# A change to a kernel

A Trainium2 kernel in raw Bass. Each change is traced through the code before it is run; then its result is given, and at the end why.

## The inputs

The reference program's inputs, by name, type and shape:

~~~text
x: float32 [50000, 256]
src: int32 [25000]
dst: int32 [25000]
edge_attr_256: float32 [25000, 256]
edge_attr_64: float32 [25000, 64]
L0_gnn_W1: float32 [256, 256]
L0_gnn_b1: float32 [256]
L0_gnn_gamma: float32 [256]
L0_gnn_beta: float32 [256]
L0_gnn_W2: float32 [256, 256]
L0_gnn_b2: float32 [256]
L0_gnn_eps: float32 [1]
L1_gnn_u: float32 [64, 128]
L1_gnn_W1: float32 [448, 512]
L1_gnn_b1: float32 [512]
L1_gnn_W2: float32 [512, 256]
L1_gnn_b2: float32 [256]
L2_gnn_W: float32 [256, 256]
L2_gnn_attn_l: float32 [8, 32]
L2_gnn_attn_r: float32 [8, 32]
L3_gnn_W: float32 [256, 256]
L3_gnn_att_src: float32 [4, 64]
L3_gnn_att_dst: float32 [4, 64]
L3_gnn_bias: float32 [256]
~~~

## The kernel

This version passes the check below. Parts that the changes do not touch are left out, as marked.

~~~python
import concourse.bass as bass
from concourse import mybir
from contextlib import ExitStack
class Step:
    def __init__(self, s, b, n):
        self.s, self.b, self.n = s, b, n
    def plus(self, d):
        t = self.b + d
        return Step(self.s + d, t % 2, self.n + t // 2)
    def known(self):
        return isinstance(self.s, int)
def run_steps(eng, total, body, start=0, peel=2, tail=2):
    first, last = (start + peel + 1) // 2, (start + total - tail) // 2
# ... lines 14 to 22 left out
class Beat:
    def __init__(self, s, i, m, period):
        self.s, self.i, self.m, self.period = s, i, m, period
    def plus(self, d):
        t = self.i + d
        return Beat(self.s + d, t % self.period, self.m + t // self.period, self.period)
# ... lines 29 to 37 left out
    first, last = -(-(start + peel) // period), (start + total - tail) // period
# ... lines 39 to 45 left out
def wait(eng, sem, value):
    if not isinstance(value, int) or value > 0:
        eng.wait_ge(sem, value)
def gnn_program(nc, x, src, dst, ea256, ea64,
# ... lines 50 to 56 left out
    P = 128
    N, D = x.shape
    E, DE = ea64.shape
    HID = w1_1.shape[1]
    H2, H3 = al_2.shape[0], as_3.shape[0]
    FH = D // P
    KH = HID // P
    J = 4
    STEP = P * J
# ... lines 66 to 68 left out
    NS = -(-N // STEP)
    NLAST = (N - (NS - 1) * STEP) // J
    ES = -(-E // STEP)
    ELAST = (E - (ES - 1) * STEP) // J
    assert (NS - 1) * STEP + NLAST * J == N and (ES - 1) * STEP + ELAST * J == E
# ... lines 74 to 79 left out
    TW0 = D + DE + 4
# ... lines 81 to 88 left out
    h1_d = nc.dram_tensor("h1_d", [NS, P, FH, STEP], F32).ap()
# ... lines 90 to 94 left out
    def node_view(t, k, cols=slice(None), start=0):
        if k.known() and k.s - start == NS - 1:
            a = t[(NS - 1) * STEP:N, cols].rearrange("(p j) d -> p j d", j=J)
            return a, NLAST
        a = t[0:(NS - 1) * STEP, cols].rearrange("(s p j) d -> s p j d", p=P, j=J)
        return a[k.s - start, :, :, :], P
    def live(k, total):
        return not (k.known() and k.s >= total)
    ctx = ExitStack()
    with ctx:
# ... lines 105 to 108 left out
        ident = sb("ident", [P, P])
# ... lines 110 to 117 left out
        W1b = sb("W1b", [P, FH, HID])
        W1e = sb("W1e", [P, HID])
        W1u = sb("W1u", [P, HID])
        W2b = sb("W2b", [P, KH, D])
        Wg = {2: sb("Wg2", [P, FH, D + 2 * H2]), 3: sb("Wg3", [P, FH, D + 2 * H3])}
        colv = sb("colv", [P, 3, FH])
        b1col = sb("b1col", [P, KH])
        u0 = sb("u0", [P, 1])
        hbias = sb("hbias", [P, KH])
# ... lines 127 to 147 left out
        def take(shape, dt=F32, parts=P):
            n = 1
            for d in shape:
                n *= d
            n += n % 2
            a = arena[0:parts, cursor[0]:cursor[0] + n]
            cursor[0] += n
            assert cursor[0] <= ARENA, cursor[0]
            if dt != F32:
                a = a.bitcast(dt)
            if len(shape) > 1:
                names = "abcd"[:len(shape)]
                pat = " ".join(names)
                m = 1
                for d in shape:
                    m *= d
                a = a[:, 0:m].rearrange(f"p ({pat}) -> p {pat}", **{c: d for c, d in zip(names, shape)})
            return a
        def fresh():
            cursor[0] = 0
        psum = ctx.enter_context(nc.psum_tensor("psum", [P, 8, 512], F32))
# ... lines 169 to 186 left out
        same = take([2, J, J * P])
# ... lines 188 to 213 left out
        def p1_sync(sp):
            sp.wait_ge(q["pad"], 2)
            for I, a in ((srcI, src), (dstI, dst)):
                sp.dma_start(I[:, 0:ES - 1, :], a[0:(ES - 1) * STEP].rearrange("(s p j) -> p s j", p=P, j=J)).then_inc(q["idx"], 16)
                sp.dma_start(I[0:ELAST, ES - 1, :], a[(ES - 1) * STEP:E].rearrange("(p j) -> p j", j=J)).then_inc(q["idx"], 16)
# ... lines 219 to 228 left out
        def p1_act_loads(act):
            loads = [(W1a[:, :, :], w1_0.rearrange("(f p) d -> p f d", p=P)),
                     (W2a[:, :, :], w2_0.rearrange("(f p) d -> p f d", p=P)),
                     (W1b[:, :, :], w1_1[0:D, :].rearrange("(f p) d -> p f d", p=P)),
                     (W1e[0:DE, :], w1_1[D:D + DE, :]),
                     (W1e[DE:P, :], w1_1[D:D + DE, :]),
                     (W1u[:, :], w1_1[D + DE:D + DE + P, :]),
# ... lines 236 to 238 left out
                     (b2a[:, :], b2_0.rearrange("(a d) -> a d", a=1).to_broadcast([P, D])),
                     (b2b[:, :], b2_1.rearrange("(a d) -> a d", a=1).to_broadcast([P, D])),
                     (bias3[:, 0:D], bias_3.rearrange("(a d) -> a d", a=1).to_broadcast([P, D])),
                     (onepe[:, :], eps_0.rearrange("(a d) -> a d", a=1).to_broadcast([P, 1])),
# ... lines 243 to 246 left out
            for k in range(KH):
                loads.append((b1col[:, k:k + 1], b1_1[k * P:(k + 1) * P].rearrange("(p a) -> p a", a=1)))
            for L, vs in ((2, (al_2, ar_2)), (3, (as_3, ad_3))):
                for i, v in enumerate(vs):
                    loads.append((att[L][:, i, :], v.rearrange("h d -> (h d)").rearrange("(a n) -> a n", a=1).to_broadcast([P, D])))
# ... lines 252 to 265 left out
        ea_v = ea256[0:(ES - 1) * STEP, :].rearrange("(s p j) d -> s p j d", p=P, j=J)
        ef_v = ea64[0:(ES - 1) * STEP, :].rearrange("(s p j) d -> s p j d", p=P, j=J)
        def p1_scalar(act):
            def load(k):
                b = k.slot(NX)
                wait(act, q["csum"], J * (k.s - NX + 1))
                if k.known() and k.s == ES - 1:
                    act.dma_start(eat[0:ELAST, b, :, :], ea256[(ES - 1) * STEP:E, :].rearrange("(p j) d -> p j d", j=J)).then_inc(e1_ea[b], 16)
                    act.dma_start(msg[0:ELAST, b, :, D:D + DE], ea64[(ES - 1) * STEP:E, :].rearrange("(p j) d -> p j d", j=J)).then_inc(e1_ea[b], 16)
                else:
                    act.dma_start(eat[:, b, :, :], ea_v[k.s, :, :, :]).then_inc(e1_ea[b], 16)
                    act.dma_start(msg[:, b, :, D:D + DE], ef_v[k.s, :, :, :]).then_inc(e1_ea[b], 16)
# ... lines 278 to 281 left out
            def body(k):
                if live(k.plus(NX - 1), ES):
                    load(k.plus(NX - 1))
                for j in range(J):
# ... lines 286 to 288 left out
                    act.activation(comb[:, k.slot(NC), j, :], psum[:, 2 + j, 0:TW0], ACT.Copy).then_inc(q["comb"], 1)
            run_beats(act, ES, body, NC, peel=NC)
            for f in range(FH):
                act.wait_ge(q["wt"], f + 1)
                act.activation(Wg[3][:, f, 0:D], psum[:, 4 + f, 0:D], ACT.Copy).then_inc(s_c["wg3"], 1)
            act.wait_ge(q["wt"], FH + KH)
            for k in range(KH):
                act.activation(hbias[:, k:k + 1], psum[:, 6, k:k + 1], ACT.Identity, bias=b1col[:, k:k + 1]).then_inc(s_c["misc"], 1)
        def p1_gpsimd(pool):
# ... lines 298 to 308 left out
            pool.memset(ident[:, :], 0.0).then_inc(s_c["id"], 1)
            pool.memset(early[:, :], 1.0).then_inc(s_c["id"], 1)
            pool.wait_ge(s_c["id"], 3)
            pool.affine_select(out=ident[:, :], in_=ident[:, :], compare_op=ALU.not_equal, fill=1.0, base=0,
# ... lines 313 to 342 left out
        def p1_vector(v):
# ... lines 344 to 352 left out
            def body(k):
                b = k.slot(2)
                if live(k.plus(1), ES):
                    first(k.plus(1))
# ... lines 357 to 363 left out
                for j in range(J):
                    v.wait_ge(q["same"], J * k.s + j + 1)
                    v.tensor_tensor_reduce(out=junk[j], in0=same[:, b, j, 0:(j + 1) * P], in1=early[:, (J - 1 - j) * P:J * P], scale=1.0, scalar=0.0,
                                           op0=ALU.mult, op1=ALU.add, accum_out=cnt[:, j:j + 1]).then_inc(q["cnt"], 1)
                v.wait_ge(q["cnt"], J * (k.s + 1))
                v.wait_ge(q["far"], k.s + 1)
                v.scalar_tensor_tensor(out=fsd, in0=cnt, scalar=0.5, in1=far, op0=ALU.is_lt, op1=ALU.mult).then_inc(q["d"], 1)
# ... lines 371 to 375 left out
                v.tensor_tensor(out=msg[:, k.slot(NX), :, 0:D], in0=xg[:, k.slot(NX), :, :], in1=eat[:, k.slot(NX), :, :], op=ALU.mult).then_inc(q["msg"], 1)
# ... lines 377 to 390 left out
            starts = firF.rearrange("p (c h j) -> p c h j", h=1, j=J).to_broadcast([P, CS, H2, J])
            link(v.tensor_scalar(NEG[:, :, :, 1:J + 1], starts, -BIG, None, ALU.mult))
            link(v.tensor_scalar(KEEP[:, :, :, 1:J + 1], starts, -1.0, 1.0, ALU.mult, ALU.add))
            link(v.tensor_tensor(out=firF[:, 0:1], in0=dI[:, 0:1], in1=dpI, op=ALU.not_equal))
            link(v.scalar_tensor_tensor(out=firF, in0=dF, scalar=float(N), in1=firF, op0=ALU.is_lt, op1=ALU.mult))
            link(v.tensor_scalar(nodP, dI, 2, P - 1, ALU.logical_shift_right, ALU.bitwise_and))
            link(v.tensor_scalar(nodS, dI, 9, None, ALU.logical_shift_right))
            link(v.scalar_tensor_tensor(out=lastF, in0=nodP, scalar=float(NS * J - J), in1=dF, op0=ALU.mult, op1=ALU.add))
            link(v.scalar_tensor_tensor(out=lastF, in0=nodS, scalar=float(J - STEP), in1=lastF, op0=ALU.mult, op1=ALU.add))
            link(v.scalar_tensor_tensor(out=lastF, in0=lastF, scalar=float(P * NS * J), in1=firF, op0=ALU.subtract, op1=ALU.mult))
# ... lines 401 to 404 left out
            link(v.scalar_tensor_tensor(out=dnF, in0=dF, scalar=trash, in1=lastF, op0=ALU.subtract, op1=ALU.mult))
# ... lines 406 to 408 left out
            link(v.tensor_tensor(out=CT[:, :], in0=CT[:, :], in1=lower, op=ALU.mult))
            link(v.tensor_reduce(cnt[:, 0:1], CT[:, :], AXX, ALU.max))
            link(v.tensor_scalar(CT[:, :], CT[:, :], -1.0, BIG, ALU.add, ALU.mult))
            link(v.tensor_tensor(out=cnt[:, 1:2], in0=dF[:, 0:1], in1=dF[:, C - 1:C], op=ALU.not_equal))
            link(v.tensor_tensor(out=cnt[:, 1:2], in0=cnt[:, 1:2], in1=lastF[:, C - 1:C], op=ALU.max))
            link(v.tensor_tensor(out=cnt[:, 2:3], in0=cnt[:, 0:1], in1=cnt[:, 1:2], op=ALU.mult))
            link(v.scalar_tensor_tensor(out=cnt[:, 3:4], in0=dF[:, 0:1], scalar=trash, in1=cnt[:, 2:3], op0=ALU.subtract, op1=ALU.mult))
# ... lines 416 to 418 left out
            for L, H in ((2, H2), (3, H3)):
                for i in range(2):
                    for f in range(FH):
                        link(v.tensor_tensor(out=mulA[:, f, :], in0=Wg[L][:, f, 0:D], in1=att[L][:, i, :], op=ALU.mult))
# ... lines 423 to 426 left out
        def p1_tensor(pe):
            pe.wait_ge(s_c["id"], 8)
            def rows(k):
# ... lines 430 to 432 left out
                for j in range(J):
                    last = pe.matmul(psum[:, b, j * P:(j + 1) * P], srcF[:, b, j:j + 1].to_broadcast([P, P]), ident[:, :],
# ... lines 435 to 437 left out
            def body(k):
                if live(k.plus(1), ES):
                    rows(k.plus(1))
# ... lines 441 to 450 left out
            for f in range(FH):
                for g in range(FH):
                    last = pe.transpose(psum[:, 4 + f, g * P:(g + 1) * P], lda[:, g, f * P:(f + 1) * P], ident[:, :])
                last.then_inc(q["wt"], 1)
            for k in range(KH):
                pe.matmul(psum[:, 6, k:k + 1], W1u[:, k * P:(k + 1) * P], u0[:, :], start=True, stop=True).then_inc(q["wt"], 1)
            pe.wait_ge(s_c["prep"], 3)
            pe.matmul(psum[:, 7, 0:P], dF[:, C - 1:C].to_broadcast([P, P]), ident[:, :], start=True, stop=True).then_inc(q["row"], 1)
# ... lines 459 to 462 left out
        hT = take([2, FH, STEP])
        h1 = take([4, FH, STEP])
# ... lines 465 to 473 left out
        def p2_sync(sp):
# ... lines 475 to 478 left out
            def body(k):
# ... lines 480 to 485 left out
                if not (k.known() and k.s < 5):
                    store(k.plus(-5))
# ... lines 488 to 492 left out
        def p2_vector(v):
            r = p2
            def h(k):
# ... lines 496 to 499 left out
                v.scalar_tensor_tensor(out=p2h[:, k.slot(2), :, :], in0=p2x[:, b, :, :], scalar=onepe[:, 0:1], in1=p2a[:, b, :, :],
                                       op0=ALU.mult, op1=ALU.add).then_inc(r["h"], 1)
            h(beat(0, 4))
            h(beat(1, 4))
            def body(k):
                if live(k.plus(2), NS):
                    h(k.plus(2))
# ... lines 507 to 520 left out
            v.tensor_tensor(out=bnA[:, :], in0=tA[:, :, 0], in1=colv[:, 1, :], op=ALU.mult).then_inc(r["fin"], 1)
            v.wait_ge(r["fin"], FH + 2)
            v.tensor_tensor(out=bnB[:, :], in0=mvb[:, :, 0], in1=bnA[:, :], op=ALU.mult).then_inc(r["fin"], 1)
# ... lines 524 to 533 left out
            pool.wait_ge(p2["fin"], FH + 1)
            pool.tensor_tensor(out=tA[:, :, 0], in0=tA[:, :, 0], in1=expo[:, 0:FH], op=ALU.pow).then_inc(p2["sq"], 1)
        def p2_scalar(act):
            r = p2
            def evac(k):
                b = k.slot(2)
                act.wait_ge(r["tr"], k.s + 1)
                wait(act, r["mm"], FH * (k.s - 1))
                for f in range(FH):
                    act.activation(hT[:, b, f, :], psum[:, 2 * b + f, :], ACT.Copy).then_inc(r["hT"], 1)
            evac(beat(0, 4))
            def body(k):
                if live(k.plus(1), NS):
                    evac(k.plus(1))
                wait(act, n_w[k.slot(4)], 16 * k.turn(4))
                wait(act, r["st"], FH * (k.s - 3))
                for g in range(FH):
                    act.wait_ge(r["mm"], FH * k.s + g + 1)
                    act.activation(h1[:, k.slot(4), g, :], psum[:, 4 + 2 * k.slot(2) + g, :], ACT.Identity, bias=colv[:, 0, g:g + 1]).then_inc(r["h1"], 1)
            run_beats(act, NS, body, 4)
        def p2_tensor(pe):
            r = p2
            def tr(k):
                b = k.slot(2)
                pe.wait_ge(r["h"], k.s + 1)
                wait(pe, r["hT"], FH * (k.s - 1))
                for f in range(FH):
                    for j in range(J):
                        last = pe.transpose(psum[:, 2 * b + f, j * P:(j + 1) * P], p2h[:, b, j, f * P:(f + 1) * P], ident[:, :])
                last.then_inc(r["tr"], 1)
            tr(beat(0, 4))
            def body(k):
                b = k.slot(2)
                if live(k.plus(1), NS):
                    tr(k.plus(1))
                pe.wait_ge(r["hT"], FH * (k.s + 1))
                wait(pe, r["h1"], FH * (k.s - 1))
                for g in range(FH):
                    for f in range(FH):
                        last = pe.matmul(psum[:, 4 + 2 * b + g, :], W1a[:, f, g * P:(g + 1) * P], hT[:, b, f, :],
                                         start=(f == 0), stop=(f == FH - 1))
                    last.then_inc(r["mm"], 1)
            run_beats(pe, NS, body, 4)
        def linker(eng, sm, k, per_step):
            c = [0]
            def link(ins):
                c[0] += 1
                assert c[0] <= per_step
                ins.then_inc(sm, 1)
                eng.wait_ge(sm, k.s * per_step + c[0])
            return link
        class Norm:
            def __init__(self, sems):
                self.st = take([J, 6])
                self.mv = take([J, 2])
                self.ve = take([J])
                self.rs = take([J])
                self.hold = take([1])
                self.s = sems
            def stats(self, v, k, r):
                for j in range(J):
                    v.bn_stats(self.st[:, j, :], r[:, j, :]).then_inc(self.s["st"], 1)
                wait(v, self.s["ve"], k.s)
                v.wait_ge(self.s["st"], J * (k.s + 1))
                v.memset(self.hold, 0.0)
                for j in range(J):
                    v.bn_aggr(self.mv[:, j, :], self.st[:, j, :]).then_inc(self.s["mv"], 1)
            def rstd(self, pool, k):
                pool.wait_ge(self.s["mv"], J * (k.s + 1))
                pool.tensor_tensor(out=self.ve, in0=self.mv[:, :, 1], in1=lneps[:, :], op=ALU.add).then_inc(self.s["ve"], 1)
                wait(pool, self.s["y"], J * k.s)
                pool.wait_ge(self.s["ve"], k.s + 1)
                pool.tensor_tensor(out=self.rs, in0=self.ve, in1=expo[:, :], op=ALU.pow).then_inc(self.s["rs"], 1)
            def scale(self, v, k, r, y):
                v.wait_ge(self.s["rs"], k.s + 1)
                for j in range(J):
                    v.tensor_scalar(y[:, j, :], r[:, j, :], self.mv[:, j, 0:1], self.rs[:, j:j + 1],
                                    ALU.subtract, ALU.mult).then_inc(self.s["y"], 1)
        fresh()
        p3h = take([2, FH, STEP])
# ... lines 614 to 632 stand in the diff
        p3_w = [sem(f"p3_w{b}") for b in range(2)]
        p3_fill = sem("p3_fill")
        XD3 = [16 * J * ((NS + 1 - b) // 2) if b < 2 else 0 for b in range(4)]
        BA, BT, BR, BB = 0, 2, 3, 6
        RING = 3
        def outA(j):
            return psum[:, BA + j // 2, (j % 2) * D:(j % 2 + 1) * D]
        def outB(j):
            return psum[:, BB + j // 2, (j % 2) * D:(j % 2 + 1) * D]
        def p3_sync(sp):
            sp.wait_ge(s_c["blank"], 2)
            sp.dma_start(FE[:, :], fe_d.rearrange("(p c) a -> p (c a)", p=P)).then_inc(s_c["fe"], 16)
            def store(k):
                sp.wait_ge(lnB.s["y"], J * (k.s + 1))
                a, n = node_view(x2_d, k)
                sp.dma_start(a, x2[0:n, k.b, :, :]).then_inc(p3_w[k.b], 16)
            def body(k):
                wait(sp, p3["y"], FH * (k.s - 1))
                sp.dma_start(p3h[:, k.b, :, :], h1_d[k.s, :, :, :]).then_inc(p3_h[k.b], 16)
                wait(sp, p3["rA"], 2 * (k.s - 1))
                a, n = node_view(x, k)
                sp.dma_start(p3x[0:n, k.b, :, :], a).then_inc(p3_x[k.b], 16)
                wait(sp, p3["em"], k.s - 1)
                a, n = node_view(tab0, k, slice(D, TW0))
                sp.dma_start(p3e[0:n, k.b, :, :], a).then_inc(p3_e[k.b], 16)
                a, n = node_view(tab, k)
                sp.dma_start(a, blank[0:n, :, :]).then_inc(p3_fill, 16)
                if not (k.known() and k.s < 4):
                    store(k.plus(-4))
            run_steps(sp, NS, body, peel=4)
            for s in range(NS - 4, NS):
                store(Step(s, s % 2, s // 2))
            for b in range(2):
                sp.wait_ge(p3_w[b], 16 * ((NS + 1 - b) // 2))
            sp.wait_ge(p3_fill, 16 * NS)
        def p3_gpsimd(pool):
            def xb(k):
                pool.wait_ge(p3_x[k.b], 16 * (k.n + 1))
                pool.tensor_tensor(out=p3x[:, k.b, :, :], in0=p3x[:, k.b, :, :],
                                   in1=b2a[:, :].rearrange("p (a d) -> p a d", a=1).to_broadcast([P, J, D]), op=ALU.add).then_inc(p3["xb"], 1)
            def x1_b(k):
                pool.wait_ge(lnA.s["y"], J * (k.s + 1))
                wait(pool, lnB.s["y"], J * (k.s - 1))
                pool.tensor_tensor(out=x1b[:, k.b, :, :], in0=x1[:, k.b, :, :],
                                   in1=b2b[:, :].rearrange("p (a d) -> p a d", a=1).to_broadcast([P, J, D]), op=ALU.add).then_inc(p3["x1b"], 1)
            for s in range(2):
                xb(at(s))
                lnA.rstd(pool, at(s))
                x1_b(at(s))
            xb(at(2))
            pool.wait_ge(s_c["xdz"], 16 * (CS + 1))
            pool.wait_ge(s_c["fe"], 32)
            def to_edges(s):
                pool.wait_ge(lnB.s["y"], J * (s + 1))
                for j in range(J):
                    pool.indirect_dma_start(out=xd_d[:, :], out_offset=bass.IndirectOffsetOnAxis(ap=FE[:, s * J + j:s * J + j + 1], axis=0),
                                            in_=x2[:, s % 2, j, :], in_offset=None, bounds_check=EP - 1, oob_is_err=False).then_inc(s_xd[s % 2], 16)
            for s in range(NS):
                if s + 2 < NS:
                    lnA.rstd(pool, at(s + 2))
                lnB.rstd(pool, at(s))
                if s + 3 < NS:
                    xb(at(s + 3))
                if s + 2 < NS:
                    x1_b(at(s + 2))
                if s > 0:
                    to_edges(s - 1)
            to_edges(NS - 1)
            for b in range(2):
                pool.wait_ge(s_xd[b], XD3[b])
        def p3_scalar(act):
            def y(k):
                act.wait_ge(p3_h[k.b], 16 * (k.n + 1))
                wait(act, p3["mmA"], J * k.s)
                for f in range(FH):
                    act.activation(p3y[:, f, :], p3h[:, k.b, f, :], ACT.Relu, bias=bnB[:, f:f + 1], scale=bnA[:, f:f + 1]).then_inc(p3["y"], 1)
            def evac(k):
                for f in range(FH):
# ... lines 711 to 717 stand in the diff
                    act.wait_ge(p3["hidw"], KH * k.s + c + 1)
                    act.activation(hid[:, c, :], psum[:, BR + c % RING, :], ACT.Relu, bias=hbias[:, c:c + 1]).then_inc(p3["hidr"], 1)
            y(at(0))
            y(at(1))
            evac(at(0))
            y(at(2))
            def body(k):
                relu(k)
                if live(k.plus(1), NS):
                    evac(k.plus(1))
                if live(k.plus(3), NS):
                    y(k.plus(3))
            run_steps(act, NS, body, tail=3)
        def p3_vector(v):
            def first(k):
                v.wait_ge(p3_e[k.b], 16 * (k.n + 1))
                v.tensor_scalar(rc, p3e[:, k.b, :, DE], 1.0, None, ALU.max).then_inc(p3["mx"], 1)
                v.wait_ge(p3["mx"], k.s + 1)
# ... lines 736 to 743 stand in the diff
                    v.tensor_tensor(out=rA[:, 2 * i:2 * i + 2, :], in0=psum[:, BA + i, :].rearrange("p (j d) -> p j d", j=2),
                                    in1=p3x[:, k.b, 2 * i:2 * i + 2, :], op=ALU.add).then_inc(p3["rA"], 1)
                v.wait_ge(p3["rA"], 2 * (k.s + 1))
                lnA.stats(v, k, rA)
                wait(v, p3["x1b"], k.s - 1)
                wait(v, p3["tr"], (FH + 1) * (k.s - 1))
                lnA.scale(v, k, rA, x1[:, k.b, :, :])
            def second(k):
                v.wait_ge(p3["x1b"], k.s + 1)
                wait(v, p3_w[k.b], 16 * k.n)
                wait(v, s_xd[k.b], 16 * J * k.n)
                for i in range(2):
                    v.wait_ge(p3["mmB"], J * k.s + 2 * i + 2)
                    v.tensor_tensor(out=x1b[:, k.b, 2 * i:2 * i + 2, :], in0=psum[:, BB + i, :].rearrange("p (j d) -> p j d", j=2),
                                    in1=x1b[:, k.b, 2 * i:2 * i + 2, :], op=ALU.add).then_inc(p3["rB"], 1)
                v.wait_ge(p3["rB"], 2 * (k.s + 1))
                lnB.stats(v, k, x1b[:, k.b, :, :])
                lnB.scale(v, k, x1b[:, k.b, :, :], x2[:, k.b, :, :])
            first(at(0))
            first(at(1))
            def body(k):
                if live(k.plus(2), NS):
                    first(k.plus(2))
# ... lines 767 to 776 stand in the diff
            def tr_x(k, f):
                wait(pe, p3["T"], (FH + 1) * k.s + f)
                pe.wait_ge(lnA.s["y"], J * (k.s + 1))
                for j in range(J):
                    last = pe.transpose(psum[:, BT, j * P:(j + 1) * P], x1[:, k.b, j, f * P:(f + 1) * P], ident[:, :])
                last.then_inc(p3["tr"], 1)
# ... lines 783 to 810 stand in the diff
                    if c == KH - 1:
                        pe.wait_ge(p3["hidr"], KH * (k.s + 1))
                    elif c == 0:
                        pe.wait_ge(p3["hidr"], KH * (k.s + 1) - 1)
                    last = pe.matmul(outB(j), hid[:, c, j * P:(j + 1) * P], W2b[:, c, :], start=(c == 0), stop=(c == KH - 1))
                last.then_inc(p3["mmB"], 1)
            mmA(at(0))
            mmA(at(1))
            for f in range(FH):
                tr_x(at(0), f)
# ... lines 821 to 829 stand in the diff
                            tr_x(nxt, j)
                        elif j == FH:
                            tr_e(nxt)
                    mmB(k, j)
            run_steps(pe, NS, body)
        PHASES.append((p1_sync, p1_scalar, p1_gpsimd, p1_vector, p1_tensor))
        PHASES.append((p2_sync, p2_scalar, p2_gpsimd, p2_vector, p2_tensor))
        PHASES.append((p3_sync, p3_scalar, p3_gpsimd, p3_vector, p3_tensor))
        once = {k: sem(f"g_{k}") for k in ("zero", "end", "old", "spread", "top", "z2", "wx", "f0", "wT", "new", "fr", "fix")}
        edge2 = {k: sem(f"g_{k}") for k in
                 ("tr", "ev", "mm", "chain", "eL", "M", "d", "w", "s", "tail", "A", "B", "S", "head", "inv", "full")}
        NG = 4
        gs = [sem(f"g_g{b}") for b in range(NG)]
        sc = [sem(f"g_s{b}") for b in range(NG)]
        gd = [sem(f"g_d{b}") for b in range(NG)]
        def edge_pass(L, xtab, H):
            fresh()
            HD = D // H
            if L == 2:
                xs = take([NG, J, D])
                xd = take([NG, J, D])
                xT = take([2, 4, P])
            else:
                xs = take([NG, J, HW])
                ad = take([CS, J, H])
                headrow = take([HW])
            row = take([NG, J, TW])
            fin = take([NG, J, TW]) if L == 2 else row
            inv = take([H, J])
            adx = take([2, H, J + 1])
            l1 = take([H, J])
            ee = take([2, H, J + 1])
            ms = take([2, 2, H, J + 1])
            dq = take([H, J])
            dd = take([2, H, J])
            ww = take([4, H, J + 1])
            tB = take([J, D])
            endrow = take([TW])
            oldrow = take([TW])
            newrow = take([TW])
            zb = take([H, P])
            wT = take([H, P])
            mx = take([H])
            mt = take([H])
            f0 = take([H])
            r = dict(edge2, **once)
            T = L - 1
            S0 = (L - 2) * CS
            S1 = S0 + CS
            F0, NF = 2, 6
            AHEAD = 3
            CHAIN = 6
            def bank(s, j):
                return F0 + (J * (s - S0) + j) % NF
            def g_sync3(sp):
                sp.dma_start(ad.rearrange("p c j h -> p (c j h)"), ad_d.rearrange("(p c) h -> p (c h)", p=P)).then_inc(gd[0], 16)
            def g_sync(sp):
                slots = xd_d.rearrange("(p c j) d -> c p j d", p=P, j=J)
                def body(k):
                    wait(sp, r["tr"], J * (k.s - NG + 1))
                    if k.known() and k.s == S0:
                        sp.dma_start(xd[:, k.slot(NG), 1:J, :], slots[0, :, 1:J, :]).then_inc(gd[k.slot(NG)], 16)
                    else:
                        sp.dma_start(xd[:, k.slot(NG), :, :], slots[k.s - S0, :, :, :]).then_inc(gd[k.slot(NG)], 16)
                run_beats(sp, CS, body, NG, start=S0)
            def g_gpsimd(pool):
                for a in (row, adx, ee, ms, ww):
                    pool.memset(a, 0.0).then_inc(r["zero"], 1)
                pool.indirect_dma_start(out=xd[:, S0 % NG, 0, :] if L == 2 else headrow[:, :], out_offset=None, in_=xtab[:, :],
                                        in_offset=bass.IndirectOffsetOnAxis(ap=fixg[:, 0:1], axis=0)).then_inc(r["head"], 16)
                def gather(s, j):
                    if j == 0 and L == 2:
                        wait(pool, r["tr"], J * (s - NG + 1))
                    elif j == 0 and s - NG >= S0:
                        pool.wait_ge(r["B"], 2 * CS + (s - NG - S0) + 1)
                    c = (s - S0) * J + j
                    pool.indirect_dma_start(out=xs[:, s % NG, j, :], out_offset=None, in_=xtab[:, :],
                                            in_offset=bass.IndirectOffsetOnAxis(ap=IDX[:, 0, c:c + 1], axis=0)).then_inc(gs[s % NG], 16)
                def scatter(s, j):
                    if L == 3:
# ... lines 910 to 931 left out
                pool.wait_ge(r["fr"], 3 * T)
                pool.wait_ge(r["new"], 3 * T)
# ... lines 934 to 937 left out
                pool.wait_ge(r["fix"], 16 * T)
            def g_tensor(pe):
                def tr(s, j):
                    if j == 0:
                        pe.wait_ge(gs[s % NG], 16 * J * (s // NG + 1))
                        pe.wait_ge(gd[s % NG], 16 * (s // NG + 1))
                        pe.wait_ge(r["head"], 16 * T)
                    wait(pe, r["ev"], J * s + j - 1)
                    for i, a in enumerate((xs, xd)):
                        for f in range(FH):
                            last = pe.transpose(psum[:, j % 2, (2 * i + f) * P:(2 * i + f + 1) * P], a[:, s % NG, j, f * P:(f + 1) * P], ident[:, :])
# ... lines 949 to 967 left out
                pe.wait_ge(r["end"], T)
                for h in range(H):
                    last = pe.matmul(psum[:, h // 4, (h % 4) * P:(h % 4 + 1) * P], endrow[:, MC + h:MC + h + 1].to_broadcast([P, P]), ident[:, :],
                                     start=True, stop=True)
                last.then_inc(r["spread"], 1)
                pe.wait_ge(r["wx"], T)
                for h in range(H):
                    last = pe.transpose(psum[:, F0 + h // 4, (h % 4) * P:(h % 4 + 1) * P], zb[:, h, :], ident[:, :])
                last.then_inc(r["spread"], 1)
                pe.wait_ge(r["wT"], T)
# ... lines 978 to 982 left out
            def g_scalar(act):
                def ev(s, j):
                    act.wait_ge(r["tr"], J * s + j + 1)
                    wait(act, r["mm"], J * s + j - 1)
                    act.activation(xT[:, j % 2, :, :], psum[:, j % 2, :].rearrange("p (i n) -> p i n", n=P), ACT.Copy).then_inc(r["ev"], 1)
# ... lines 988 to 991 left out
                def tail(s):
                    act.wait_ge(r["s"], s + 1)
                    wait(act, sc[s % NG], 16 * J * (s // NG))
                    act.activation(fin[:, s % NG, :, SC:SC + AW].rearrange("p j (t h) -> p t j h", t=2)[:, :, :, 0:H],
                                   ms[:, s % 2, :, :, 1:J + 1].rearrange("p t h j -> p t j h"), ACT.Copy).then_inc(r["tail"], 1)
                act.wait_ge(r["zero"], 5 * T)
# ... lines 998 to 1014 left out
                act.wait_ge(r["z2"], 2 * T)
                act.activation(zb, zb, ACT.Exp).then_inc(r["wx"], 1)
                act.activation(f0, mx, ACT.Exp).then_inc(r["f0"], 1)
                act.wait_ge(r["spread"], 3 * T - 1)
                act.activation(wT, psum[:, F0:F0 + H // 4, :].rearrange("p a (h n) -> p (a h) n", n=P), ACT.Copy).then_inc(r["wT"], 1)
            def heads(a):
                return a.rearrange("p (h a) -> p h a", a=1).to_broadcast([P, H, HD])
            def g_vector(v):
                v.wait_ge(r["zero"], 5 * T)
# ... lines 1024 to 1026 left out
                def body(s):
# ... lines 1028 to 1047 left out
                    scan(adx[:, b, :, :], KEEP[:, g, 0:H, :], adx[:, b, :, :], ALU.mult, ALU.add).then_inc(r["chain"], 1)
# ... lines 1049 to 1056 left out
                    v.scalar_tensor_tensor(out=ee[:, b, :, cur], in0=l1, scalar=SLOPE, in1=l1, op0=ALU.mult, op1=ALU.max).then_inc(r["eL"], 1)
# ... lines 1058 to 1067 left out
                    scan(sums, w1, w2, ALU.mult, ALU.add).then_inc(r["s"], 1)
                    if L == 2:
                        for h in range(2):
                            v.tensor_tensor(out=tB[:, 2 * h:2 * h + 2, :].rearrange("p j (h c) -> p j h c", h=H),
                                            in0=psum[:, pair(h), 0:D].rearrange("p j (h c) -> p j h c", h=H),
                                            in1=w2[:, :, cols(h)].rearrange("p h (j a) -> p j h a", a=1).to_broadcast([P, 2, H, HD]), op=ALU.mult).then_inc(r["B"], 1)
                    else:
                        v.tensor_tensor(out=tB.rearrange("p j (h c) -> p j h c", h=H), in0=xs[:, c, :, 0:D].rearrange("p j (h c) -> p j h c", h=H),
                                        in1=w2[:, :, cur].rearrange("p h (j a) -> p j h a", a=1).to_broadcast([P, J, H, HD]), op=ALU.mult).then_inc(r["B"], 1)
                    if L == 3:
                        wait(v, sc[c], 16 * J * (s // NG))
                    for j in range(J):
                        prev = row[:, c, j - 1, 0:D] if j else row[:, (c - 1) % NG, J - 1, 0:D]
                        wait(v, r["S"], J * s + j)
                        v.tensor_tensor(out=row[:, c, j, 0:D].rearrange("p (h c) -> p h c", h=H),
                                        in0=prev.rearrange("p (h c) -> p h c", h=H), in1=heads(w1[:, :, 1 + j]), op=ALU.mult).then_inc(r["A"], 1)
# ... lines 1084 to 1094 left out
                    v.tensor_tensor(out=fin[:, c, :, 0:D].rearrange("p j (h c) -> p j h c", h=H), in0=row[:, c, :, 0:D].rearrange("p j (h c) -> p j h c", h=H),
                                    in1=inv.rearrange("p h (j a) -> p j h a", a=1).to_broadcast([P, J, H, HD]), op=ALU.mult).then_inc(r["full"], 1)
                if L == 3:
                    v.wait_ge(gd[0], 16 * ((CS + NG - 1) // NG + 1))
                    v.wait_ge(r["head"], 16 * T)
# ... lines 1100 to 1111 left out
                v.wait_ge(r["spread"], 3 * T - 2)
                v.tensor_tensor(out=zb, in0=psum[:, 0:H // 4, :].rearrange("p a (h n) -> p (a h) n", n=P),
                                in1=CT[:, :].rearrange("p (a n) -> p a n", a=1).to_broadcast([P, H, P]), op=ALU.add).then_inc(r["top"], 1)
                v.wait_ge(r["top"], 3 * T - 2)
                v.tensor_reduce(mx, zb, AXX, ALU.max).then_inc(r["top"], 1)
                v.wait_ge(r["top"], 3 * T - 1)
                v.wait_ge(r["old"], 16 * T)
                v.tensor_tensor(out=mt, in0=mx, in1=oldrow[:, MC:MC + H], op=ALU.max).then_inc(r["top"], 1)
                v.wait_ge(r["top"], 3 * T)
                v.tensor_tensor(out=zb, in0=zb, in1=mt.rearrange("p (h a) -> p h a", a=1).to_broadcast([P, H, P]), op=ALU.subtract).then_inc(r["z2"], 1)
                v.tensor_tensor(out=mx, in0=oldrow[:, MC:MC + H], in1=mt, op=ALU.subtract).then_inc(r["z2"], 1)
                v.wait_ge(r["f0"], T)
                v.tensor_copy(newrow, endrow).then_inc(r["fr"], 1)
                v.wait_ge(r["fr"], 3 * T - 2)
                v.tensor_copy(newrow[:, MC:MC + H], mt).then_inc(r["new"], 1)
                v.tensor_tensor(out=newrow[:, SC:SC + H], in0=oldrow[:, SC:SC + H], in1=f0, op=ALU.mult).then_inc(r["new"], 1)
                v.wait_ge(r["new"], 3 * T - 1)
                old_weight = newrow[:, SC:SC + H] if L == 2 else f0
                v.tensor_tensor(out=newrow[:, 0:D].rearrange("p (h c) -> p h c", h=H),
                                in0=oldrow[:, 0:D].rearrange("p (h c) -> p h c", h=H), in1=heads(old_weight), op=ALU.mult).then_inc(r["new"], 1)
                v.wait_ge(r["new"], 3 * T)
                v.wait_ge(r["spread"], 3 * T)
                v.tensor_tensor(out=newrow[:, 0:D], in0=psum[:, F0 + 2, 0:D], in1=newrow[:, 0:D], op=ALU.add).then_inc(r["fr"], 1)
                v.tensor_tensor(out=newrow[:, SC:SC + H], in0=psum[:, F0 + 3, 0:H], in1=newrow[:, SC:SC + H], op=ALU.add).then_inc(r["fr"], 1)
                if L == 2:
                    v.wait_ge(r["fr"], 3 * T)
# ... lines 1138 to 1141 left out
                    v.tensor_tensor(out=newrow[:, 0:D].rearrange("p (h c) -> p h c", h=H),
                                    in0=newrow[:, 0:D].rearrange("p (h c) -> p h c", h=H), in1=heads(mx), op=ALU.mult).then_inc(r["full"], 1)
            return g_sync if L == 2 else g_sync3, g_scalar, g_gpsimd, g_vector, g_tensor
        nodes = {k: sem(f"n_{k}") for k in ("mn", "ex", "elu", "r", "st", "mv", "ve", "rs", "nm", "y")}
        nodes2 = {k: sem(f"n2_{k}") for k in ("tr", "xT", "mm", "hs")}
        nodes3 = {k: sem(f"n3_{k}") for k in ("small", "d", "w", "cc", "oS", "oh", "o")}
        def node_pass(L, xin, xout, H):
# ... lines 1149 to 1161 left out
            if L == 2:
                xT = take([FH, STEP])
# ... lines 1164 to 1176 left out
            r = dict(nodes, **(nodes2 if L == 2 else nodes3))
# ... lines 1178 to 1189 left out
            def n_sync(sp):
# ... lines 1191 to 1199 left out
                def body(k):
# ... lines 1201 to 1213 left out
                    if not (k.known() and k.s < NB + 1):
                        store(k.plus(-NB - 1))
# ... lines 1216 to 1220 left out
            def n_tensor2(pe):
                def body(k):
                    pe.wait_ge(r["y"], J * (k.s + 1))
                    wait(pe, r["xT"], FH * k.s)
                    for f in range(FH):
                        for j in range(J):
                            last = pe.transpose(psum[:, f, j * P:(j + 1) * P], y[:, k.slot(NB), j, f * P:(f + 1) * P], ident[:, :])
# ... lines 1228 to 1235 left out
            def n_tensor3(pe):
                def body(k):
# ... lines 1238 to 1241 left out
                    for i in range(2):
                        for n, a in enumerate((oh, oS)):
                            last = pe.matmul(psum[:, b + i, :], ident[:, :], a[:, k.slot(2), 2 * i:2 * i + 2, :].rearrange("p j d -> p (j d)"),
# ... lines 1245 to 1275 left out
            def n_scalar(act):
                def evac(k):
                    act.wait_ge(r["tr"], k.s + 1)
                    wait(act, r["mm"], k.s)
                    for f in range(FH):
                        act.activation(xT[:, f, :], psum[:, f, :], ACT.Copy).then_inc(r["xT"], 1)
# ... lines 1282 to 1289 left out
                def body(k):
                    if L == 3 and live(k.plus(2), NS):
                        exps(k.plus(2))
                    if not (k.known() and k.s == 0):
                        normed(act, k.plus(-1))
                    if live(k.plus(1), NS):
                        relu_exp(act, k.plus(1))
                    if L == 2 and not (k.known() and k.s == 0):
                        evac(k.plus(-1))
# ... lines 1299 to 1324 left out
            def n_gpsimd3(pool):
                def shared(k):
# ... lines 1327 to 1329 left out
                    for i, a, t, done in ((1, oh, ht, "oh"), (0, oS, tt, "oS")):
                        pool.tensor_tensor(out=a[:, b, :, :].rearrange("p j (h c) -> p j h c", h=H), in0=t[:, k.slot(NB), :, 0:D].rearrange("p j (h c) -> p j h c", h=H),
                                           in1=cc[:, b, i, :, :].rearrange("p j (h a) -> p j h a", a=1).to_broadcast([P, J, H, HD]), op=ALU.mult).then_inc(r[done], 1)
                shared(beat(0, NB))
                shared(beat(1, NB))
                def body(k):
                    rstd(pool, k)
                    if live(k.plus(2), NS):
                        shared(k.plus(2))
                run_beats(pool, NS, body, NB)
            def n_vector(v):
                def to_rows(k):
# ... lines 1342 to 1345 left out
                    v.tensor_tensor(out=hs[:, b, :, :], in0=psum[:, 2:2 + J, 0:HW],
                                    in1=bias3[:, :].rearrange("p (a d) -> p a d", a=1).to_broadcast([P, J, HW]), op=ALU.add).then_inc(r["hs"], 1)
                def factors3(k):
# ... lines 1349 to 1355 left out
                    v.scalar_tensor_tensor(out=es, in0=l1, scalar=SLOPE, in1=l1, op0=ALU.mult, op1=ALU.max).then_inc(r["small"], 1)
# ... lines 1357 to 1362 left out
                def shares3(k):
# ... lines 1364 to 1366 left out
                    v.tensor_tensor(out=t1, in0=s, in1=ww[:, 0, :, :], op=ALU.mult).then_inc(r["small"], 1)
# ... lines 1368 to 1373 left out
                    v.tensor_tensor(out=cc[:, k.slot(2), :, :, :].rearrange("p i j h -> p i (j h)"), in0=ww.rearrange("p i j h -> p i (j h)"),
                                    in1=den.rearrange("p (a j) h -> p a (j h)", a=1).to_broadcast([P, 2, J * H]), op=ALU.mult).then_inc(r["cc"], 1)
                def shift(k):
                    b = k.slot(2)
                    v.wait_ge(r["rs"], k.s + Z + 1)
                    v.scalar_tensor_tensor(out=nm[:, b, :], in0=mv[:, b, :, 0], scalar=-1.0, in1=rsd[:, b, :], op0=ALU.mult, op1=ALU.mult).then_inc(r["nm"], 1)
# ... lines 1380 to 1383 left out
                def body(k):
# ... lines 1385 to 1390 left out
                    v.scalar_tensor_tensor(out=rr[:, b, :, :], in0=xt[:, k.slot(NB), :, :], scalar=float(L - 1), in1=unit(k), op0=ALU.mult, op1=ALU.add).then_inc(r["r"], 1)
                    if not (k.known() and k.s == 0):
                        shift(k.plus(-1))
# ... lines 1394 to 1397 left out
                    if L == 3 and live(k.plus(2), NS):
                        factors3(k.plus(2))
# ... lines 1400 to 1403 left out
                    if L == 3 and live(k.plus(2), NS):
                        shares3(k.plus(2))
                    if L == 2 and not (k.known() and k.s < 2):
                        to_rows(k.plus(-2))
# ... lines 1408 to 1462 left out
~~~

## The check

Each version is built for the chip and then run in the instruction-level simulator with its race detector on. The run must end, and the outputs must be finite and agree with the reference within bounds. A version can fail by a data race, a semaphore race, a deadlock, NaN or inf, wrong values, a read of memory that it has not written, or a refusal by the build. The simulator fills memory that was never written with NaN and refuses most reads of bytes that still belong to an earlier tile. The race detector takes semaphore waits and drains, with what follows from them, as order. Queue order serves between TensorE's matmuls and transposes, except in the row-tile case below; on another engine it does not order a compute instruction's write after an earlier compute instruction's read, whatever the distance. It also counts as data races, when nothing orders them, two engines on one PSUM bank and 32-partition quadrant, reads included; two matmuls from different row tiles of one tiling mode into one bank and quadrant; and two Pool instructions in which different Q7 cores both read or both write the same 16 partitions, the cores being counted from each operand's start partition. A wait on an engine's compute instruction covers its earlier compute instructions. Most reads of SBUF or PSUM bytes last written under another tensor's name are refused, padding included.

## Change 1, to the kernel above

~~~diff
--- before.py
+++ after.py
@@ -614,19 +614,19 @@
         p3y = take([FH, STEP])
         p3x = take([2, J, D])
         p3e = take([2, J, DE + 4])
-        em = take([2, J, 2, DE])
+        em = take([2, J, DE])
         rc = take([J])
         rA = take([J, D])
         x1 = take([2, J, D])
         x1b = take([2, J, D])
         x1T = take([FH, STEP])
-        eT = take([STEP])
+        eT = take([J // 2, P])
         hid = take([KH, STEP])
         x2 = take([2, J, D])
         lnA = Norm({k: sem(f"lnA_{k}") for k in ("st", "mv", "ve", "rs", "y")})
         lnB = Norm({k: sem(f"lnB_{k}") for k in ("st", "mv", "ve", "rs", "y")})
         p3 = {k: sem(f"p3_{k}") for k in ("y", "xb", "mmA", "rA", "mx", "rc", "em", "tr", "T", "hidw", "hidr",
-                                          "x1b", "mmB", "rB")}
+                                          "x1b", "mmB", "rB", "half")}
         p3_h = [sem(f"p3_h{b}") for b in range(2)]
         p3_x = [sem(f"p3_x{b}") for b in range(2)]
         p3_e = [sem(f"p3_e{b}") for b in range(2)]
@@ -711,7 +711,7 @@
                     act.wait_ge(p3["tr"], (FH + 1) * k.s + f + 1)
                     act.activation(x1T[:, f, :], psum[:, BT, :], ACT.Copy).then_inc(p3["T"], 1)
                 act.wait_ge(p3["tr"], (FH + 1) * (k.s + 1))
-                act.activation(eT, psum[:, BT, :], ACT.Copy).then_inc(p3["T"], 1)
+                act.activation(eT, psum[:, BT, 0:STEP // 2].rearrange("p (i n) -> p i n", n=P), ACT.Copy).then_inc(p3["T"], 1)
             def relu(k):
                 wait(act, p3["mmB"], J * k.s)
                 for c in range(KH):
@@ -736,8 +736,8 @@
                 v.reciprocal(rc, rc).then_inc(p3["rc"], 1)
                 v.wait_ge(p3["rc"], k.s + 1)
                 wait(v, p3["tr"], (FH + 1) * (k.s - 1))
-                v.tensor_tensor(out=em[:, k.b, :, :, :], in0=p3e[:, k.b, :, 0:DE].rearrange("p j (a d) -> p j a d", a=1).to_broadcast([P, J, 2, DE]),
-                                in1=rc.rearrange("p (j a d) -> p j a d", a=1, d=1).to_broadcast([P, J, 2, DE]), op=ALU.mult).then_inc(p3["em"], 1)
+                v.tensor_tensor(out=em[:, k.b, :, :], in0=p3e[:, k.b, :, 0:DE],
+                                in1=rc.rearrange("p (j d) -> p j d", d=1).to_broadcast([P, J, DE]), op=ALU.mult).then_inc(p3["em"], 1)
                 v.wait_ge(p3["xb"], k.s + 1)
                 for i in range(2):
                     v.wait_ge(p3["mmA"], J * k.s + 2 * i + 2)
@@ -767,10 +767,10 @@
                 second(k)
             run_steps(v, NS, body)
         def p3_tensor(pe):
-            def mmA(k):
+            def mmA(k, columns=range(J)):
                 pe.wait_ge(p3["y"], FH * (k.s + 1))
                 wait(pe, p3["rA"], 2 * k.s)
-                for j in range(J):
+                for j in columns:
                     for f in range(FH):
                         last = pe.matmul(outA(j), p3y[:, f, j * P:(j + 1) * P], W2a[:, f, :], start=(f == 0), stop=(f == FH - 1))
                     last.then_inc(p3["mmA"], 1)
@@ -783,28 +783,16 @@
             def tr_e(k):
                 pe.wait_ge(p3["T"], (FH + 1) * k.s + FH)
                 pe.wait_ge(p3["em"], k.s + 1)
-                for j in range(J):
-                    last = pe.transpose(psum[:, BT, j * P:(j + 1) * P], em[:, k.b, j, :, :].rearrange("p a d -> p (a d)"), ident[:, :])
+                for i in range(J // 2):
+                    last = pe.transpose(psum[:, BT, i * P:(i + 1) * P], em[:, k.b, 2 * i:2 * i + 2, :].rearrange("p a d -> p (a d)"), ident[:, :])
                 last.then_inc(p3["tr"], 1)
-            def edges(c):
-                h = (c % 2) * DE
-                pe.matmul(psum[:, BR + c % RING, :], W1e[h:h + DE, c * P:(c + 1) * P], eT[h:h + DE, :], start=True, stop=False)
             def nodes(c):
                 for f in range(FH):
-                    last = pe.matmul(psum[:, BR + c % RING, :], W1b[:, f, c * P:(c + 1) * P], x1T[:, f, :], start=False, stop=(f == FH - 1))
-                last.then_inc(p3["hidw"], 1)
-            def hidden(k):
-                pe.wait_ge(p3["T"], (FH + 1) * (k.s + 1))
-                wait(pe, p3["hidr"], KH * k.s)
-                edges(0)
-                edges(1)
-                nodes(0)
-                nodes(1)
-                pe.wait_ge(p3["hidr"], KH * k.s + 1)
-                edges(2)
-                edges(3)
-                nodes(2)
-                nodes(3)
+                    pe.matmul(psum[:, BR + c % RING, :], W1b[:, f, c * P:(c + 1) * P], x1T[:, f, :], start=(f == 0), stop=False)
+            def edges(c, a, done):
+                h = a * DE
+                o = psum[:, BR + c % RING, :].rearrange("p (i a n) -> p i a n", a=2, n=P)[:, :, a, :]
+                return pe.matmul(o, W1e[h:h + DE, c * P:(c + 1) * P], eT[h:h + DE, :, :], start=False, stop=done)
             def mmB(k, j):
                 wait(pe, p3["rB"], 2 * k.s)
                 for c in range(KH):
@@ -821,9 +809,27 @@
             tr_e(at(0))
             def body(k):
                 nxt = k.plus(1)
-                hidden(k)
+                pe.wait_ge(p3["T"], (FH + 1) * (k.s + 1))
+                wait(pe, p3["hidr"], KH * k.s)
+                nodes(0)
+                nodes(1)
+                edges(0, 0, False).then_inc(p3["half"], 1)
+                edges(1, 1, False).then_inc(p3["half"], 1)
+                nodes(2)
+                pe.wait_ge(p3["half"], KH * k.s + 2)
+                edges(0, 1, True).then_inc(p3["hidw"], 1)
+                edges(1, 0, True).then_inc(p3["hidw"], 1)
                 if live(k.plus(2), NS):
-                    mmA(k.plus(2))
+                    mmA(k.plus(2), range(J - 1))
+                pe.wait_ge(p3["hidr"], KH * k.s + 1)
+                nodes(3)
+                edges(2, 0, False).then_inc(p3["half"], 1)
+                edges(3, 1, False).then_inc(p3["half"], 1)
+                if live(k.plus(2), NS):
+                    mmA(k.plus(2), range(J - 1, J))
+                pe.wait_ge(p3["half"], KH * k.s + 4)
+                edges(2, 1, True).then_inc(p3["hidw"], 1)
+                edges(3, 0, True).then_inc(p3["hidw"], 1)
                 for j in range(J):
                     if live(nxt, NS):
                         if j < FH:
~~~

### Trace

1. The hunks in order.
 - `em` loses its duplicated axis (`[2, J, DE]`). `eT` becomes `[J // 2, P]`. The semaphore `half` is added.
 - `evac` copies half of bank BT=2 into `eT`.
 - `first` writes `em` without the doubling.
 - `mmA` gains `columns`.
 - `tr_e` makes two transposes of column pairs. `edges` and `nodes` are rewritten for banks 3, 4, 5, and `hidden` goes.
 - `body` of `p3_tensor` inlines the hidden matmuls, with `half` waits and `mmA` split 3+1.

2. Shapes. W1e holds the same DE rows at `W1e[0:DE, :]` and `W1e[DE:P, :]`, which fills 128 partitions if DE=64, and `eT` and `h = a * DE` agree with that. The four `edges` chunks 0..3 match KH=4. `take([J // 2, P])` gives `[P, 2, 128]`. The activation input `psum[:, BT, 0:256]` viewed as `(i n)` is also `[P, 2, 128]`. `em[:, k.b, :, :]`, `p3e[:, k.b, :, 0:DE]` and the broadcast of `rc` are all `[P, 4, 64]`. The arena use shrinks: `em` by 512 words and `eT` by 256, so space is not a question.

3. Do the transposed features land where `edges` expects them? Transpose i takes `em[:, k.b, 2i:2i+2, :]`, 128 contiguous elements. Partition a*64+d of `eT[:, i, :]` is then feature d of row group j=2i+a. `edges(c, a)` reads partitions a*64..a*64+63 and writes `"p (i a n) -> p i a n"` at `[:, :, a, :]`, which is columns (2i+a)*128 onward. For a=1, i=1 this is columns 384..511, j=3. This matches the column order of x1T and of `hid[:, c, j * P:(j + 1) * P]`. The two halves a=0 and a=1 cover all 512 columns once each, so each chunk gets one edge contribution per column.

4. Written bits. `nodes(c)` uses `start=(f == 0)` over all 512 columns of its bank, so its first matmul clears and sets every column. Its second matmul adds, and `edges` with `start=False` adds too. The output stays within one bank, 256 columns. For c=0 the a=0 columns get no matmul with stop set, as `edges(0, 0, False)` is their last. The Trainium skill page on PSUM states that `last_mm` behaves as 0x0 and has no observable effect, so the values are complete. Whether the simulator keeps stricter book on stop is not shown.

5. Row tiles. Matmuls at rows 0..63 and 64..127 in one bank and quadrant must be ordered by a wait or an explicit drain. Step s, KH=4, runs as follows.
 - `edges(0,0)`: rows 0, bank 3, half 4s+1.
 - `edges(1,1)`: rows 64, bank 4, half 4s+2. The banks differ, so this is legal.
 - `nodes(2)`: bank 5, all rows.
 - wait half >= 4s+2.
 - `edges(0,1)`: rows 64, bank 3. `edges(1,0)`: rows 0, bank 4. Both predecessors in those banks are done.
 - wait hidr >= 4s+1, then `nodes(3)`: bank 3%3=0, so bank 3.
 - `edges(2,0)`: rows 0, bank 5, half 4s+3. `edges(3,1)`: rows 64, bank 3, half 4s+4.
 - wait half >= 4s+4, then `edges(2,1)` in bank 5 and `edges(3,0)` in bank 3.
 Every in-bank crossing has its half wait. Four increments a step match the constant `KH * k.s`: step 0 waits for 2 and 4, step 1 for 6 and 8.

6. Do crossings remain between steps? Bank 4 ends step s with `edges(1,0)` at rows 0 and next sees `edges(1,1)` at rows 64. Between them stands `wait(pe, p3["hidr"], KH * k.s)`, met only when all relus of step s have run, and relu 1 waited for hidw 4s+2. Bank 5, `edges(2,1)` then `edges(2,0)`, closes by the same wait. Bank 3, from `edges(0,0)` to `edges(3,1)`, lies behind half 4s+2. The full-row matmuls of `nodes` overlap both row tiles and are of another tiling mode, so they are no pair of that rule.

7. Cross-engine bank use. relu c reads bank 3+c%3 after hidw 4s+c+1.
 - relu 0 reads bank 3 after `edges(0,1)`, the last write of chunk 0. PE returns to bank 3 only in `nodes(3)`, after hidr 4s+1.
 - relu 1 reads bank 4 after 4s+2. Bank 4 is idle until the next step.
 - relu 2 reads bank 5 after 4s+3, from `edges(2,1)`. `nodes(2)` of the next step waits hidr 4(s+1).
 - relu 3 reads bank 3 after 4s+4, from `edges(3,0)`.
 The early `nodes(2)` in bank 5 is covered by the hidr wait at the body's top.

8. Semaphore question: can hidw 4s+1 be met by `edges(1,0)` (rows 0) before `edges(0,1)` (rows 64) completes? These are now adjacent increments from different row tiles, where the old ones came from full-row matmuls. The Trainium skill page on the TensorEngine states that matmuls are pc-monotone in start and in end, with packed row tiles among those traced. The check says that a wait on an engine's compute instruction covers its earlier compute ones. Completion order therefore names `edges(0,1)` as the first increment. A detector that drops completion order across row tiles would object here, so some risk stays. The half waits need both increments of a pair, and the next pair is issued after the wait, so they are unambiguous.

9. Split `mmA(k+2)`. Columns 0, 1 go to bank 0, columns 2 and 3 to bank 1. The increments still come in order 4(s+2)+1..+4. `first` reads bank 0 after +2 and bank 1 after +4, so no vector read falls between column 2 and column 3. Column 3's start clears the bits of bank 1, but column 2 has finished accumulating and keeps its data. Both calls wait rA 2*(s+2), issued by `first(k+1)`. `y(k+3)` overwrites `p3y` only after mmA 4*(s+3), which is column 3's increment.

10. Deadlock? At the new order PE waits hidr 4s+1 after issuing `edges(0,1)` and three mmA columns. relu 0 needs hidw 4s+1 and mmB 4s, both from earlier instructions. The mmA columns need y up to k+2, which ACT issues at the end of body(k-1), and rA of first(k+1), which the vector engine issues in body(k-1). Neither needs anything later from PE body(k). The half waits concern earlier PE instructions only. In the last two steps `live` drops both mmA calls, and the counts of half and hidw are unchanged. For s=0 the wait on hidr is for 0 and is skipped, while half 2 and hidr 1 are reached.

11. `eT` and `em` reuse. ACT writes `eT` for k+1 after tr (FH+1)*(s+2), the increment of `tr_e(nxt)`, issued after `edges(3, 0, True)`, so all reads of `eT` are covered. x1T for k+1 is written after `tr_x(nxt, 0)`, issued after `nodes(3)`. PE reads the new `eT` after T (FH+1)*(s+1). `em[k.b]` is rewritten after tr (FH+1)*(s-1), the `tr_e` of s-2. `tr_e` writes 256 columns of bank 2 and ACT reads exactly those, freshly written.

12. Weighing. No certain fault was found. The riskiest new access is the pair `edges(0,1)` / `edges(0,0)` from different row tiles in bank 3, closed by `pe.wait_ge(p3["half"], KH * k.s + 2)`. The remaining doubts are the hidw increments across row tiles and columns with no stop flag. The first is closed by in-order completion, the second, for the values, by the inert `last_mm`; whether the simulator keeps stricter book on stop is not shown. The forecast is a pass.

Verdict before the run: it passes the check (chance of passing: 76 in 100).

### Result

The version passed the check. It also gave the right result on a Trainium2 chip.

## Why change 1 passed

A near version failed with a data race:

~~~text
PsumBankConflict: PSUM bank conflict (core 0): PE WRITE(psum) and the earlier PE WRITE(psum) both use PSUM bank 4, partitions 0-31, and nothing orders them: the earlier instruction is PE instruction #1899 and engine PE is only synchronized with PE instructions through #1897. PSUM collision: two Tensor Engine matmuls from different row tiles (stationary operands at SBUF partitions 64 and 0, tiling mode 64x128) write the same PSUM bank quadrant (partitions 0-127 and 0-127) without ordering. The PE array runs different row tiles of one tiling mode concurrently; on trn2 this is NRT error 1004 (PSUM_COLLISION) at 4 or more fp32 columns per matmul and silently wrong sums at 1-2 columns.
[cut]
~~~

From that version to this one (the hunks that bear on the fault; one other is left out):

~~~diff
--- before.py
+++ after.py
@@ -627,5 +627,5 @@
         lnB = Norm({k: sem(f"lnB_{k}") for k in ("st", "mv", "ve", "rs", "y")})
         p3 = {k: sem(f"p3_{k}") for k in ("y", "xb", "mmA", "rA", "mx", "rc", "em", "tr", "T", "hidw", "hidr",
-                                          "x1b", "mmB", "rB")}
+                                          "x1b", "mmB", "rB", "half")}
         p3_h = [sem(f"p3_h{b}") for b in range(2)]
         p3_x = [sem(f"p3_x{b}") for b in range(2)]
@@ -787,28 +787,11 @@
                     last = pe.transpose(psum[:, BT, i * P:(i + 1) * P], em[:, k.b, 2 * i:2 * i + 2, :].rearrange("p a d -> p (a d)"), ident[:, :])
                 last.then_inc(p3["tr"], 1)
-            def edges(c, a):
+            def nodes(c):
+                for f in range(FH):
+                    pe.matmul(psum[:, BR + c % RING, :], W1b[:, f, c * P:(c + 1) * P], x1T[:, f, :], start=(f == 0), stop=False)
+            def edges(c, a, done):
                 h = a * DE
                 o = psum[:, BR + c % RING, :].rearrange("p (i a n) -> p i a n", a=2, n=P)[:, :, a, :]
-                pe.matmul(o, W1e[h:h + DE, c * P:(c + 1) * P], eT[h:h + DE, :, :], start=True, stop=False)
-            def nodes(c):
-                for f in range(FH):
-                    last = pe.matmul(psum[:, BR + c % RING, :], W1b[:, f, c * P:(c + 1) * P], x1T[:, f, :], start=False, stop=(f == FH - 1))
-                last.then_inc(p3["hidw"], 1)
-            def hidden(k):
-                pe.wait_ge(p3["T"], (FH + 1) * (k.s + 1))
-                wait(pe, p3["hidr"], KH * k.s)
-                edges(0, 0)
-                edges(1, 1)
-                edges(1, 0)
-                edges(0, 1)
-                nodes(0)
-                nodes(1)
-                pe.wait_ge(p3["hidr"], KH * k.s + 1)
-                edges(2, 0)
-                edges(3, 1)
-                edges(3, 0)
-                edges(2, 1)
-                nodes(2)
-                nodes(3)
+                return pe.matmul(o, W1e[h:h + DE, c * P:(c + 1) * P], eT[h:h + DE, :, :], start=False, stop=done)
             def mmB(k, j):
                 wait(pe, p3["rB"], 2 * k.s)
@@ -827,7 +810,25 @@
             def body(k):
                 nxt = k.plus(1)
-                hidden(k)
+                pe.wait_ge(p3["T"], (FH + 1) * (k.s + 1))
+                wait(pe, p3["hidr"], KH * k.s)
+                nodes(0)
+                nodes(1)
+                edges(0, 0, False).then_inc(p3["half"], 1)
+                edges(1, 1, False).then_inc(p3["half"], 1)
+                nodes(2)
+                pe.wait_ge(p3["half"], KH * k.s + 2)
+                edges(0, 1, True).then_inc(p3["hidw"], 1)
+                edges(1, 0, True).then_inc(p3["hidw"], 1)
                 if live(k.plus(2), NS):
-                    mmA(k.plus(2))
+                    mmA(k.plus(2), range(J - 1))
+                pe.wait_ge(p3["hidr"], KH * k.s + 1)
+                nodes(3)
+                edges(2, 0, False).then_inc(p3["half"], 1)
+                edges(3, 1, False).then_inc(p3["half"], 1)
+                if live(k.plus(2), NS):
+                    mmA(k.plus(2), range(J - 1, J))
+                pe.wait_ge(p3["half"], KH * k.s + 4)
+                edges(2, 1, True).then_inc(p3["hidw"], 1)
+                edges(3, 0, True).then_inc(p3["hidw"], 1)
                 for j in range(J):
                     if live(nxt, NS):
~~~

The easiest place to break is the two row tiles of `W1e` and `eT`. `edges(c, 0)` uses partitions 0 to 63 and `edges(c, 1)` uses 64 to 127, yet both write the bank of chunk c. The check counts two matmuls from different row tiles of one tiling mode in one bank and quadrant as a race when nothing orders them. The message adds that the PE array runs them concurrently, so queue order does not help.

`edges(0, 0, False)` and `edges(1, 1, False)` go to banks 3 and 4 and each increments `half`. `pe.wait_ge(p3["half"], KH * k.s + 2)` precedes the opposite tiles in those banks. `KH * k.s + 4` does the same for banks 5 and 3. Across steps, `wait(pe, p3["hidr"], KH * k.s)` closes the crossings.

The near version issued `edges(1, 1)` and then `edges(1, 0)` with no wait. The message's bank 4, with stationary partitions 64 and then 0, likely names this pair, since bank 4 serves chunk 1 alone.

The near version also gave every `edges` call `start=True`. By the PSUM page of the Trainium skill, the second start in a bank clears the first's bits, so `nodes` would overwrite one half's edge term (not run). Here only the first `nodes` matmul, over all 512 columns, starts the bank.

The trace in hindsight. The forecast was right. Step 5 decided it, with step 6 for the crossings between steps and step 4 for the start flags. The waits recount to `half` 4s+2 and 4s+4, four increments a step.

Step 11 is false in one number: it says PE reads the new `eT` "after T (FH+1)*(s+1)". For step k+1, whose data that sentence discusses, the wait is (FH+1)*(s+2).

The pass settles for the checker the doubt of step 8, `hidw` increments from adjacent different row tiles. It also settles that of step 4, columns whose last matmul has `stop=False`; the right result on the chip agrees with both there.

To carry over. When a full-height matmul is split into half-height ones at partitions 0 and 64 that share a PSUM bank and quadrant, check that a semaphore wait or an explicit drain stands between every two different row tiles there, across loop steps too, and that only the first matmul starts the bank.
